# Expert phase of the feed-forward stage: pacing of weight loads from the Pool engine, and placement of the down-weight splits on ScalarE and VectorE

A Trainium2 kernel in raw Bass, reviewed for correctness before it was run.

## The reference

~~~python
import numpy as np
import jax
import jax.numpy as jnp
def _softmax(x, axis=-1):
    return jax.nn.softmax(x, axis=axis)
def _gelu(x):
    return jax.nn.gelu(x, approximate=True)
def _silu(x):
    return jax.nn.silu(x)
def _sigmoid(x):
    return jax.nn.sigmoid(x)
def _layernorm(x, axis=-1, eps=1e-05):
    m = jnp.mean(x, axis=axis, keepdims=True)
    v = jnp.var(x, axis=axis, keepdims=True)
    return (x - m) / jnp.sqrt(v + eps)
def _scatter_add(tgt, idx, src, axis=0):
    return tgt.at[idx].add(src)
def _segment_sum(src, seg, n):
    return jax.ops.segment_sum(src, seg, n)
kernel_name = 'mk_macaron_d1_jaxref_r8_9a9d88'
def setup_inputs(seed: int=0):
    np.random.seed(seed)
    _w = jnp.asarray
    def _L0_attn_setup():
        import jax, jax.numpy as jnp
        import numpy as np
        B, T, C = (2, 256, 256)
        NH, NKV, HD = (16, 8, 32)
        SOFTCAP = 50.0
        ROPE_BASE = 10000.0
        def _rotate_half(x):
            x1, x2 = (x[..., :x.shape[-1] // 2], x[..., x.shape[-1] // 2:])
            return jnp.concatenate((-x2, x1), axis=-1)
        def _rope_cos_sin(t, head_dim, dtype):
            inv_freq = 1.0 / ROPE_BASE ** (jnp.arange(0, head_dim, 2, dtype=jnp.int32).astype(jnp.float32) / head_dim)
            pos = jnp.arange(t, dtype=jnp.float32)
            freqs = pos[:, None] * inv_freq[None, :]
            emb = jnp.concatenate((freqs, freqs), axis=-1)
            return (jnp.cos(emb).astype(dtype)[None, None], jnp.sin(emb).astype(dtype)[None, None])
        key = jax.random.key(seed)
        ks = jax.random.split(key, 5)
        s = 0.02
        return {'X': jax.random.normal(ks[0], (B, T, C), dtype=jnp.float32), 'Wq': jax.random.normal(ks[1], (C, NH * HD), dtype=jnp.float32) * s, 'Wk': jax.random.normal(ks[2], (C, NKV * HD), dtype=jnp.float32) * s, 'Wv': jax.random.normal(ks[3], (C, NKV * HD), dtype=jnp.float32) * s, 'Wo': jax.random.normal(ks[4], (NH * HD, C), dtype=jnp.float32) * s}
    _L0_attn_in = _L0_attn_setup()
    def _L0_ffn_setup():
        import jax, jax.numpy as jnp
        import numpy as np
        B, S, H = (2, 256, 256)
        E, K, F = (32, 4, 176)
        FS = 704
        EPS = 1e-06
        CAP = 128
        key = jax.random.key(seed)
        ks = jax.random.split(key, 10)
        s = 0.02
        return {'hidden_states': jax.random.normal(ks[0], (B, S, H), jnp.float32), 'w_norm': 1.0 + 0.02 * jax.random.normal(ks[1], (H,), jnp.float32), 'w_router': s * jax.random.normal(ks[2], (H, E), jnp.float32), 'w_gate': s * jax.random.normal(ks[3], (E, H, F), jnp.float32), 'w_up': s * jax.random.normal(ks[4], (E, H, F), jnp.float32), 'w_down': s * jax.random.normal(ks[5], (E, F, H), jnp.float32), 'sw_gate': s * jax.random.normal(ks[6], (H, FS), jnp.float32), 'sw_up': s * jax.random.normal(ks[7], (H, FS), jnp.float32), 'sw_down': s * jax.random.normal(ks[8], (FS, H), jnp.float32), 'w_shared_gate': s * jax.random.normal(ks[9], (H, 1), jnp.float32)}
    _L0_ffn_in = _L0_ffn_setup()
    _d = {'L0_attn_X': _L0_attn_in['X'], 'L0_attn_Wq': _L0_attn_in['Wq'], 'L0_attn_Wk': _L0_attn_in['Wk'], 'L0_attn_Wv': _L0_attn_in['Wv'], 'L0_attn_Wo': _L0_attn_in['Wo'], 'L0_ffn_w_norm': _L0_ffn_in['w_norm'], 'L0_ffn_w_router': _L0_ffn_in['w_router'], 'L0_ffn_w_gate': _L0_ffn_in['w_gate'], 'L0_ffn_w_up': _L0_ffn_in['w_up'], 'L0_ffn_w_down': _L0_ffn_in['w_down'], 'L0_ffn_sw_gate': _L0_ffn_in['sw_gate'], 'L0_ffn_sw_up': _L0_ffn_in['sw_up'], 'L0_ffn_sw_down': _L0_ffn_in['sw_down'], 'L0_ffn_w_shared_gate': _L0_ffn_in['w_shared_gate']}
    _x0 = _d['L0_attn_X']
    _d['L0_attn_X'] = jax.random.normal(jax.random.fold_in(jax.random.key(seed), 1), (16, 256, 256), dtype=_x0.dtype)
    del _x0
    return _d
def reference(L0_attn_X, L0_attn_Wq, L0_attn_Wk, L0_attn_Wv, L0_attn_Wo, L0_ffn_w_norm, L0_ffn_w_router, L0_ffn_w_gate, L0_ffn_w_up, L0_ffn_w_down, L0_ffn_sw_gate, L0_ffn_sw_up, L0_ffn_sw_down, L0_ffn_w_shared_gate):
    def _L0_attn_ref(X, Wq, Wk, Wv, Wo):
        import jax, jax.numpy as jnp
        import numpy as np
        B, T, C = (2, 256, 256)
        NH, NKV, HD = (16, 8, 32)
        SOFTCAP = 50.0
        ROPE_BASE = 10000.0
        def _rotate_half(x):
            x1, x2 = (x[..., :x.shape[-1] // 2], x[..., x.shape[-1] // 2:])
            return jnp.concatenate((-x2, x1), axis=-1)
        def _rope_cos_sin(t, head_dim, dtype):
            inv_freq = 1.0 / ROPE_BASE ** (jnp.arange(0, head_dim, 2, dtype=jnp.int32).astype(jnp.float32) / head_dim)
            pos = jnp.arange(t, dtype=jnp.float32)
            freqs = pos[:, None] * inv_freq[None, :]
            emb = jnp.concatenate((freqs, freqs), axis=-1)
            return (jnp.cos(emb).astype(dtype)[None, None], jnp.sin(emb).astype(dtype)[None, None])
        b, t, c = X.shape
        n_rep = NH // NKV
        q = (X @ Wq).reshape(b, t, NH, HD).transpose(0, 2, 1, 3)
        k = (X @ Wk).reshape(b, t, NKV, HD).transpose(0, 2, 1, 3)
        v = (X @ Wv).reshape(b, t, NKV, HD).transpose(0, 2, 1, 3)
        cos, sin = _rope_cos_sin(t, HD, X.dtype)
        q = q * cos + _rotate_half(q) * sin
        k = k * cos + _rotate_half(k) * sin
        k = jnp.repeat(k, n_rep, axis=1)
        v = jnp.repeat(v, n_rep, axis=1)
        scale = 256.0 ** (-0.5)
        att = jnp.einsum('bhqd,bhkd->bhqk', q, k) * scale
        att = SOFTCAP * jnp.tanh(att / SOFTCAP)
        causal = jnp.tril(jnp.ones((t, t), dtype=bool))
        att = jnp.where(causal[None, None], att, -jnp.inf)
        att = jax.nn.softmax(att, axis=-1)
        y = jnp.einsum('bhqk,bhkd->bhqd', att, v)
        y = y.transpose(0, 2, 1, 3).reshape(b, t, NH * HD)
        return y @ Wo
    def _L0_ffn_ref(hidden_states, w_norm, w_router, w_gate, w_up, w_down, sw_gate, sw_up, sw_down, w_shared_gate):
        import jax, jax.numpy as jnp
        import numpy as np
        B, S, H = (2, 256, 256)
        E, K, F = (32, 4, 176)
        FS = 704
        EPS = 1e-06
        CAP = 128
        inp = hidden_states
        xf = inp.astype(jnp.float32)
        var = jnp.mean(xf * xf, axis=-1, keepdims=True)
        x = (w_norm * (xf * jax.lax.rsqrt(var + EPS))).astype(inp.dtype)
        Bq, Sq, Hq = x.shape
        x = x.reshape(-1, Hq)
        T = Bq * Sq
        logits = x @ w_router
        probs = jax.nn.softmax(logits.astype(jnp.float32), axis=-1)
        w_topk, sel = jax.lax.top_k(probs, K)
        w_topk = w_topk.astype(x.dtype)
        flat_e = sel.reshape(-1)
        order = jnp.argsort(flat_e)
        sorted_e = flat_e[order]
        counts = jnp.zeros((E,), jnp.int32).at[flat_e].add(1)
        starts = jnp.cumsum(counts) - counts
        pos = jnp.arange(T * K) - starts[sorted_e]
        tok = order // K
        valid = pos < CAP
        dest = jnp.where(valid, pos, CAP)
        buf = jnp.zeros((E, CAP + 1, Hq), x.dtype).at[sorted_e, dest].set(x[tok])
        buf = buf[:, :CAP]
        g = jnp.einsum('ech,ehf->ecf', buf, w_gate)
        u = jnp.einsum('ech,ehf->ecf', buf, w_up)
        y = jnp.einsum('ecf,efh->ech', jax.nn.silu(g) * u, w_down)
        wv = w_topk.reshape(-1)[order] * valid.astype(x.dtype)
        gath = y[sorted_e, jnp.minimum(pos, CAP - 1)]
        out = jnp.zeros((T, Hq), x.dtype).at[tok].add(gath * wv[:, None])
        sh = jax.nn.silu(x @ sw_gate) * (x @ sw_up) @ sw_down
        sh = jax.nn.sigmoid(x @ w_shared_gate) * sh
        out = out + sh
        return inp + out.reshape(Bq, Sq, Hq)
    x = L0_attn_X
    x = x + 0.5 * _L0_ffn_ref(_layernorm(x, axis=-1), L0_ffn_w_norm, L0_ffn_w_router, L0_ffn_w_gate, L0_ffn_w_up, L0_ffn_w_down, L0_ffn_sw_gate, L0_ffn_sw_up, L0_ffn_sw_down, L0_ffn_w_shared_gate)
    x = x + _L0_attn_ref(_layernorm(x, axis=-1), L0_attn_Wq, L0_attn_Wk, L0_attn_Wv, L0_attn_Wo)
    x = x + 0.5 * _L0_ffn_ref(_layernorm(x, axis=-1), L0_ffn_w_norm, L0_ffn_w_router, L0_ffn_w_gate, L0_ffn_w_up, L0_ffn_w_down, L0_ffn_sw_gate, L0_ffn_sw_up, L0_ffn_sw_down, L0_ffn_w_shared_gate)
    return x
_drawn_inputs = setup_inputs
def setup_inputs(seed=0):
    import zlib
    import numpy as np
    out = dict(_drawn_inputs(seed))
    spreads = {}
    factors = {'L0_attn_Wq': 8.0,
     'L0_attn_Wk': 8.0,
     'L0_attn_Wv': 3.769,
     'L0_attn_Wo': 3.772,
     'L0_ffn_w_norm': 8.0,
     'L0_ffn_w_router': 8.0,
     'L0_ffn_w_gate': 8.0,
     'L0_ffn_w_up': 8.0,
     'L0_ffn_w_down': 8.0,
     'L0_ffn_sw_gate': 6.956,
     'L0_ffn_sw_up': 6.87,
     'L0_ffn_sw_down': 6.856,
     'L0_ffn_w_shared_gate': 8.0}
    for name, (base, spread) in spreads.items():
        noise = np.random.default_rng([zlib.crc32(name.encode()), seed]).standard_normal(out[name].shape)
        drawn = base * np.exp(spread * noise) if base else spread * noise
        out[name] = jnp.asarray(drawn.astype(out[name].dtype))
    for name, factor in factors.items():
        out[name] = (out[name] * factor).astype(out[name].dtype)
    return out
~~~

## The kernel before

This version passed the check below.

Parts that the change does not touch are left out, as marked.

~~~python
from contextlib import ExitStack
import numpy as np
import concourse.bass as bass
from concourse import mybir
P = 128
F32 = mybir.dt.float32
F32R = mybir.dt.float32r
BF16 = mybir.dt.bfloat16
I32 = mybir.dt.int32
U32 = mybir.dt.uint32
ALU = mybir.AluOpType
ACT = mybir.ActivationFunctionType
AX = mybir.AxisListType
SEQS, SEQ, C = 16, 256, 256
T = SEQS * SEQ
KC = C // P
HEADS, KV_HEADS, HD = 16, 8, 32
REP = HEADS // KV_HEADS
E, TOPK, FE = 32, 4, 176
FS = 704
CAP = 128
LN_EPS, RMS_EPS = 1e-5, 1e-6
BLK = 512
NB = T // BLK
TJ = BLK // P
MT = 6
LAST = FS - 5 * P
GU = 2 * MT - 1
RW = E + 2
PAD = P
UNDERFLOW = -104.0
SOFTCAP = 50.0
QK_SCALE = 256.0 ** -0.5
FD = FE // 2
HELD_W = 4
HELD_D = 3
HELD_ROWS = 6
HELD_Y = 4
HELD_X = 4
ZW = C + E
HELD_F = 3
STORES = (2,) * (HELD_X - 1) + (TJ, 1)
LAST_ORDER = (2, 3, 0, 1)
TILES = T // P
WARM = 36
# ... lines 46 to 55 left out
def wait_apart(engine, sem, value, marks):
    engine.wait_ge(sem, value)
    engine.sem_inc(marks, 1)
def split_matmul(nc, out, w_hi, w_lo, x_hi, x_lo, first, last):
    nc.tensor.matmul(out, w_hi, x_hi, start=first, stop=False)
    nc.tensor.matmul(out, w_lo, x_hi, start=False, stop=False)
    return nc.tensor.matmul(out, w_hi, x_lo, start=False, stop=last)
class SharedWeights:
# ... lines 64 to 89 left out
    def load_up(self, sp):
        sp.dma_start(self.up[:], self.ins["sw_up"].rearrange("(k p) f -> p k f", p=P)).then_inc(self.up_loaded, 16)
    def load_down(self, sp):
        sp.dma_start(self.down[:, 0:MT - 1, :], self.ins["sw_down"][0:(MT - 1) * P, :].rearrange("(c p) n -> p c n", p=P)
                     ).then_inc(self.down_loaded, 16)
        for at in (slice(0, LAST), slice(LAST, P)):
            sp.dma_start(self.down[at, MT - 1, :], self.ins["sw_down"][(MT - 1) * P:FS, :]).then_inc(self.down_loaded, 16)
    def high_gate_up(self, act, first, behind):
        for n in range(first, behind):
# ... lines 99 to 101 left out
            act.copy(hi, raw).then_inc(self.hi_made, 1)
    def high_down(self, pool):
        pool.wait_ge(self.down_loaded, 48)
        pool.tensor_copy(self.m.down_hi[:], self.down[:]).then_inc(self.down_hi_made, 1)
    def low_gate_up(self, dve, first, behind):
        for n in range(first, behind):
            hi, lo, raw = self.gu_splits[n]
            dve.wait_ge(self.hi_made, n + 1)
            dve.tensor_tensor(lo, raw, hi.bitcast(F32), ALU.subtract).then_inc(self.lo_made, 1)
    def low_down(self, dve):
        dve.wait_ge(self.down_hi_made, 1)
        for hi, lo, raw in self.down_splits:
# ... lines 114 to 231 left out
def setup(nc, m, ins, front, weights, scratch, sem):
# ... lines 233 to 245 left out
    def on_sync(sp):
# ... lines 247 to 257 left out
        weights.load_up(sp)
        weights.load_down(sp)
        sp.wait_ge(made, 2)
        for rows in (m.z_rows, m.acc1, m.acc2):
# ... lines 262 to 319 left out
def ffn(nc, m, tag, acc, front, ins, attention_next=False):
    ctx = ExitStack()
    with ctx:
        def sb(name, shape, dt, scope=ctx):
            return scope.enter_context(nc.sbuf_tensor(f"{name}_{tag}", shape, dt))
        def psum(name, shape):
            return ctx.enter_context(nc.psum_tensor(f"{name}_{tag}", shape, F32))
        signals = []
        begun = {}
        def sem(name, total=0):
            if name not in m.shared:
                m.shared[name] = (nc.alloc_semaphore(name=name), total)
# ... lines 332 to 341 left out
        ROUTES = ((0, 1, 2), (2, 3, 4), (4, 5, 6), (6, 7, None))
        MERGED = 4
        LEAD = 16
        EARLY = 3
        HALVES, THIRDS = 2, 3
        PIECES = GU * HALVES + TJ * THIRDS
        LAST_PIECE = (NB - MERGED) * PIECES
        COMBINED = NB - 1
        SPLITS_FROM = LEAD + 5 * E // 2
        COMBINE_AT = [LAST_PIECE - 12, LAST_PIECE - 9, LAST_PIECE - 7]
        x = front.x
        x_hi = sb("x_hi", [P, HELD_X - 1, KC, BLK], F32R)
        x_lo = sb("x_lo", [P, HELD_X - 1, KC, BLK], F32R)
        gathered_rows = sb("rows", [P, HELD_ROWS, ZW], F32)
        slots = sb("slots", [P, E], I32)
        start = sb("start", [P, E8], F32)
        end = sb("end", [P, E8], F32)
        local = sb("local", [P, 2, 4], F32)
        token = sb("token", [P, 2, 4], F32)
        sb("apart", [P, E8 * P], mybir.dt.uint8)
        weights, attention_weights = None, None
        with ExitStack() as until_routed:
            z = sb("z", [P, 2, TJ, C], F32, until_routed)
            x_hi_fourth = sb("x_hi_fourth", [P, KC, BLK], F32R, until_routed)
            x_lo_fourth = sb("x_lo_fourth", [P, KC, BLK], F32R, until_routed)
            base_fourth = sb("base_fourth", [P, TJ, C], F32, until_routed)
            probs = sb("probs", [P, 2, TJ, E], F32, until_routed)
            if attention_next:
                weights = SharedWeights(nc, m, ins, lambda name, shape, dt: sb(name, shape, dt, until_routed), sem)
        in_tile = sb("in_tile", [P, E8, P], BF16)
        below = sb("below", [P, 2, 4, P - 1], BF16)
        with ExitStack() as until_listed:
            to_end = sb("to_end", [P, E8, P], BF16, until_listed)
        silu_e = sb("silu_e", [P, 2, FE], F32)
        prod = sb("prod", [P, 2, FE], F32)
        xT = sb("xT", [P, 2, KC, CAP], F32)
        prodT_hi = sb("prodT_hi", [FD, 2, CAP], F32R)
        prodT_lo = sb("prodT_lo", [FD, 2, CAP], F32R)
        w_down = sb("w_down", [FD, HELD_D, 2, C], F32)
        w_down_hi = sb("w_down_hi", [FD, 2, 2, C], F32R)
        w_down_lo = sb("w_down_lo", [FD, 2, 2, C], F32R)
        if attention_next:
            attention_weights = AttentionWeights(nc, m, ins, sb, sem)
        w_gu = sb("w_gu", [P, HELD_W, 2, KC, FE], F32)
        half_gate = sb("half_gate", [P, NB, TJ], F32)
        base = sb("base", [P, HELD_X, TJ, C], F32)
        if attention_next:
            attention_weights.q = sb("raw_q", [P, KC, HEADS * HD], F32)
            attention_weights.list_splits()
        x_hi_third = sb("x_hi_third", [P, KC, BLK], F32R)
        x_lo_third = sb("x_lo_third", [P, KC, BLK], F32R)
        warm = sb("warm", [P, 1], F32)
        logitsT = sb("logitsT", [P, BLK], F32)
        row_max = sb("row_max", [P, TJ], F32)
        d = sb("d", [P, TJ, E], F32)
        top = sb("top", [P, TJ, 8], F32)
        top_at = sb("top_at", [P, TJ, 8], U32)
        top_f = sb("top_f", [P, TOPK, TJ], F32)
        chosen = sb("chosen", [P, TJ * TOPK, E], BF16)
        exps = sb("exps", [P, TJ, E], F32)
        gate_in = sb("gate_in", [P, TJ], F32)
        exp_gate = sb("exp_gate", [P, TJ], F32)
        total = sb("total", [P, TJ], F32)
        inv_total = sb("inv_total", [P, TJ], F32)
        gate_den = sb("gate_den", [P, TJ], F32)
        counts = sb("counts", [P, 2, P], BF16)
        silu = sb("silu", [P, 2, BLK], F32)
        act_gu = sb("act_gu", [P, 2, BLK], F32)
        a_hi = sb("a_hi", [P, MT, BLK], F32R)
        a_lo = sb("a_lo", [P, MT - 1, BLK], F32R)
        rank = sb("rank", [P, E8, P], BF16)
        absent = sb("absent", [P, 2, 4], F32)
        begin = setup(nc, m, ins, front, weights, act_gu, sem) if attention_next else None
        spare = w_gu[:].rearrange("p n a k f -> p (n a k f)")[:, 0:2 * TJ * C].rearrange("p (q j c) -> p q j c", q=2, j=TJ)
        x_hi = [x_hi[:, n] for n in range(HELD_X - 1)] + [x_hi_third[:], x_hi_fourth[:]]
        x_lo = [x_lo[:, n] for n in range(HELD_X - 1)] + [x_lo_third[:], x_lo_fourth[:]]
        y = base[:, HELD_X - 1]
        base = [base[:, n] for n in range(HELD_X)] + [base_fourth[:]]
        back = [x[:, 0], x[:, 1], spare[:, 0], spare[:, 1]]
        zT = [psum(f"zT{k}", [P, BLK]) for k in range(KC)]
        small = psum("small", [P, BLK])
        logits = small[:, 0:TJ * RW].rearrange("p (j e) -> p j e", e=RW)
        upto = small[:, 256:256 + P]
        starts = small[:, 0:E8]
        gu = [psum(f"gu{n}", [P, BLK]) for n in range(3)]
        down = [psum(f"down{n}", [P, 2, C]) for n in range(2)]
        xT_ps = zT[0][:, 0:KC * CAP].rearrange("p (k c) -> p k c", k=KC)
        gu_ps = zT[1][:, 0:2 * FE].rearrange("p (a f) -> p a f", a=2)
        y_ps = gu[2][:, 0:C]
        prodT_ps = gu[2][0:FD, C:].rearrange("p (k c) -> p k c", k=2)
        z_ready = sem("z_ready", TJ * NB)
        base_ready = sem("base_ready", TJ * NB)
        z_stored = [sem(f"z_stored{n}", 16 * (NB // 2)) for n in range(2)]
        probs_stored = [sem(f"probs_stored{n}", 16 * (NB // 2)) for n in range(2)]
# ... lines 436 to 441 left out
        top_ready = sem("top_ready", NB)
        chosen_ready = sem("chosen_ready", NB)
        exps_ready = sem("exps_ready", 2 * NB)
        warmed = sem("warmed", NB)
        probs_ready = sem("probs_ready", NB)
        pos_ready = sem("pos_ready", NB)
        counted = sem("counted", NB)
        counts_stored = [sem(f"counts_stored{n}", 16 * (NB // 2)) for n in range(2)]
        rank_loaded = sem("rank_loaded", 16 * 4)
        starts_ready = sem("starts_ready", 1)
        list_step = sem("list_step", 3 + 2 * (E // 4))
        in_tile_ready = sem("in_tile_ready", 1)
        listed_ready = sem("listed_ready", E // 4)
        lists_ready = sem("lists_ready", E // 4)
        gu_ready = sem("gu_ready", GU * NB)
        silu_ready = sem("silu_ready", MT * NB)
        prod_ready = sem("prod_ready", MT * NB)
        a_hi_ready = sem("a_hi_ready", MT * NB)
        a_lo_ready = sem("a_lo_ready", MT * NB)
        down_ready = sem("down_ready", 2 * (NB - 1) + TJ)
        out_ready = sem("out_ready", TJ * NB)
        out_stored = [sem(f"out_stored{n}", 16 * STORES[n]) for n in range(HELD_X + 1)]
        base_stored = sem("base_stored", 16 * (NB - MERGED))
        reloaded = [sem(f"reloaded{n}", 16) for n in range(NB - MERGED)]
        combined = sem("combined", COMBINED - MERGED)
        w_gu_loaded = [sem(f"w_gu_loaded{n}", 32 * (E // HELD_W)) for n in range(HELD_W)]
        w_down_loaded = [sem(f"w_down_loaded{n}", 16 * len(range(n, E, HELD_D))) for n in range(HELD_D)]
        w_down_hi_made = sem("w_down_hi_made", E)
        w_down_lo_made = sem("w_down_lo_made", E)
        gathered = [sem(f"gathered{n}", 16 * len(range(n, E, HELD_ROWS))) for n in range(HELD_ROWS)]
        xT_ready = sem("xT_ready", E)
        xT_copied = sem("xT_copied", E)
        gu_done = sem("gu_done", E)
        silu_done = sem("silu_done", E)
        prod_done = sem("prod_done", E)
        prodT_ready = sem("prodT_ready", E)
        prodT_hi_ready = sem("prodT_hi_ready", E)
        prodT_lo_ready = sem("prodT_lo_ready", E)
        y_ready = sem("y_ready", E)
        y_scaled = sem("y_scaled", E)
        added = sem("added", 16 * E)
        weights_due = sem("weights_due", E)
        def block_rows(dram, b):
            return dram[b * BLK:(b + 1) * BLK, :].rearrange("(j p) c -> p j c", p=P)
        def held(b):
            return {MERGED - 1: HELD_X, NB - 1: HELD_X - 1}.get(b, b % HELD_X)
        def down_bank(b, j):
            if b < NB - 1:
                return down[j // 2][:, j % 2, :]
            return (down[0][:, 0, :], down[1][:, 0, :], gu[2][:, 0:C], small[:, 0:C])[j]
        def gu_bank(b, c):
            return gu[c % 3] if b < MERGED else gu[c % 2]
        def listed(r):
            bank = gu[2] if r == 1 else small
            return bank[:].rearrange("p (n t) -> p n t", t=P)
        def piece_of(p):
            return MERGED + p // PIECES, p % PIECES
        def pieces_beside(e):
            first = LEAD + 2 * e + e // 2
            return range(first, first + 2 + e % 2)
        behind_experts = pieces_beside(E - 1)[-1] + 1
        def product_at(i):
            if i == GU * HALVES - 1:
                return MT - 1
            return (i - 3) // 4 if i < GU * HALVES and i % 4 == 3 else None
        pe, act, dve = nc.tensor, nc.scalar, nc.vector
        def turn(r):
            at_least(pe, lT_taken, r)
            for j in range(TJ):
                reached(pe, z_ready, TJ * r + j + 1)
                for k in range(KC):
                    last = nc.tensor.transpose(zT[k][:, j * P:(j + 1) * P], z[:, r % 2, j, k * P:(k + 1) * P], m.ident[:])
                    if j == TJ - 1:
                        last.then_inc(zT_ready, 1)
        def first_router():
            for k in range(KC):
                reached(pe, hi_ready, k + 1)
                nc.tensor.matmul(down[0][:].rearrange("p j c -> p (j c)"), m.router_hi[:, k, :], x_hi[0][:, k, :],
                                 start=k == 0, stop=False)
                nc.tensor.matmul(down[0][:].rearrange("p j c -> p (j c)"), m.router_lo[:, k, :], x_hi[0][:, k, :],
                                 start=False, stop=False)
            for k in range(KC):
                reached(pe, lo_ready, k + 1)
# ... lines 525 to 558 left out
        def on_sync(sp, before, following):
# ... lines 560 to 595 left out
            def load_gate_up(e):
                for half, name in enumerate(("w_gate", "w_up")):
                    sp.dma_start(w_gu[:, e % HELD_W, half, :, :], ins[name][e].rearrange("(p k) f -> p k f", k=KC)
                                 ).then_inc(w_gu_loaded[e % HELD_W], 16)
            def load_down(e):
                at_least(sp, w_down_lo_made, e - HELD_D + 1)
                sp.dma_start(w_down[:, e % HELD_D, :, :], ins["w_down"][e].rearrange("(p k) n -> p k n", k=2)
                             ).then_inc(w_down_loaded[e % HELD_D], 16)
            def slot(b, f, r, s):
                if s is not None:
                    load_x(s + 1)
                store_counts(f)
                store_probs(f)
                if b > 0:
                    store_base(b + 3)
                if s is not None:
                    if s + 2 < NB:
                        load_x(s + 2)
                    store_z(s)
                if r == NB - 1:
                    for e in range(EARLY):
                        load_gate_up(e)
                store_counts(r)
                if r == NB - 1:
                    load_ranks()
                if s is not None and s + 1 < NB:
                    store_z(s + 1)
                store_probs(r)
                store_out(b)
            if begin:
                begin.on_sync(sp)
                load_x(2)
            store_z(0)
            store_z(1)
            if before:
                before.wait_stored(sp)
            if attention_weights:
                attention_weights.load_tables(sp)
            for b in range(MERGED):
                slot(b, *ROUTES[b])
            store_base(NB - 1)
            reached(sp, out_stored[HELD_X], 16)
            for q in range(2):
                reached(sp, z_stored[q], 16 * (NB // 2))
                reached(sp, probs_stored[q], 16 * (NB // 2))
            load_down(0)
            load_down(1)
            reached(sp, gathered[1], 16)
            load_down(2)
            load_gate_up(EARLY)
            for e in range(HELD_W, E):
                reached(sp, weights_due, e - HELD_W + 1)
                reached(sp, gu_done, e - HELD_W + 1)
                load_gate_up(e)
                load_down(e - 1)
            reached(sp, weights_due, E - HELD_D)
            load_down(E - 1)
            if attention_weights:
                attention_weights.load_projections(sp)
            reached(sp, added, 16 * E)
            if following:
                for b in range(2):
                    following.load_norm(sp, b)
            for b in range(MERGED, NB):
                reload(b)
            if following:
                for b in range(2, following.held):
                    following.load_norm(sp, b)
            for b in range(MERGED, COMBINED):
                store_out(b)
            for n in range(TJ):
                store_last(n)
            for n in range(HELD_X):
                reached(sp, out_stored[n], 16 * STORES[n])
            if following:
                sp.sem_inc(following.ffn_stored, 1)
        def on_gpsimd(pool, before, following):
            def make_base(r):
                q = r % HELD_F
                reached(pool, front.base_scales_ready, r + 1)
                if MERGED <= r < NB - 1:
                    reached(pool, out_stored[held(r)], 16)
                for j in range(TJ):
                    pool.tensor_scalar(base[held(r)][:, j, :], front.blocks[q][:, j, :], front.base_scale[:, q, j:j + 1],
                                       front.base_shift[:, q, j:j + 1], ALU.mult, ALU.add).then_inc(base_ready, 1)
            def gather(e):
                n = e % HELD_ROWS
                reached(pool, lists_ready, e // 4 + 1)
                at_least(pool, y_scaled, e - HELD_ROWS + 1)
                pool.indirect_dma_start(
                    out=gathered_rows[:, n, :], out_offset=None, in_=m.z_rows,
                    in_offset=bass.IndirectOffsetOnAxis(ap=slots[:, e:e + 1], axis=0),
                    bounds_check=last_row, oob_is_err=False).then_inc(gathered[n], 16)
            def add(e):
                at_least(pool, added, 16 * e)
                reached(pool, y_scaled, e + 1)
                pool.indirect_dma_start(
                    out=acc, out_offset=bass.IndirectOffsetOnAxis(ap=slots[:, e:e + 1], axis=0),
                    in_=y[:, e % HELD_Y, :], in_offset=None, compute_op=ALU.add,
                    bounds_check=last_row, oob_is_err=True).then_inc(added, 16)
            last_row = pool.to_reg(T + PAD - 1)
            if begin:
                begin.on_gpsimd(pool)
            if before:
                before.last_output(pool)
                make_base(0)
                make_base(1)
                front.scales(pool, 2)
                make_base(2)
            else:
                make_base(0)
                front.scales(pool, 1)
                weights.high_down(pool)
                make_base(1)
                front.scales(pool, 2)
                make_base(2)
            for r in range(3, NB - 2):
                front.scales(pool, r)
                make_base(r)
            for r in range(NB - 2, NB):
                front.scales(pool, r)
            for r in range(NB - 2, NB):
                make_base(r)
            for q in range(2):
                reached(pool, z_stored[q], 16 * (NB // 2))
                reached(pool, probs_stored[q], 16 * (NB // 2))
            if begin:
                begin.rows_cleared(pool)
            for e in range(HELD_ROWS):
                gather(e)
            for b in range(MERGED):
                reached(pool, out_stored[held(b)], 16)
            reached(pool, base_stored, 16 * (NB - MERGED))
            for e in range(E):
                add(e)
                if e + HELD_ROWS < E:
                    gather(e + HELD_ROWS)
                pool.sem_inc(weights_due, 1)
        def on_tensor(pe, before, following):
            def turn_logits(r):
                reached(pe, lT_taken, r + 1)
                at_least(pe, counted, r)
                for j in range(TJ):
                    last = nc.tensor.transpose(logits[:, j, :], logitsT[0:RW, j * P:(j + 1) * P], m.ident[0:RW, 0:RW])
                last.then_inc(logits_ready, 1)
            def count(r):
                reached(pe, chosen_ready, r + 1)
                for k in range(TOPK):
                    last = nc.tensor.matmul(upto[:], chosen[:, k * TJ:(k + 1) * TJ, :].rearrange("p j e -> p (j e)"),
                                            m.upto[:], start=k == 0, stop=k == TOPK - 1)
                last.then_inc(pos_ready, 1)
            def tile_starts():
                reached(pe, counted, NB)
                reached(pe, rank_loaded, 16 * 4)
                nc.tensor.matmul(starts, m.earlier[:], rank[:, :, P - 1], start=True, stop=True).then_inc(starts_ready, 1)
            def find(r):
                reached(pe, in_tile_ready, 1)
                at_least(pe, lists_ready, r if r > 2 else r - 1)
                for n in range(4):
                    g, e = divmod(r * 4 + n, E8)
                    at = slice(g * TILES, (g + 1) * TILES)
                    last = nc.tensor.matmul(listed(r)[:, n, :], in_tile[at, e, :], rank[at, e, :], start=True, stop=True)
                last.then_inc(listed_ready, 1)
            def gate_up(b, c, k):
                if k == 0:
                    if weights and b == 0:
                        reached(pe, weights.lo_made, c + 1 if c < GU - 1 else GU + 1)
                    behind = 3 if b < MERGED else 2
                    if c < behind:
                        at_least(pe, prod_ready, MT * b)
                    elif (c - behind) % 2 == 0:
                        reached(pe, silu_ready, b * MT + (c - behind) // 2 + 1)
                    else:
                        reached(pe, prod_ready, b * MT + (c - behind) // 2 + 1)
                last = split_matmul(nc, gu_bank(b, c)[:], m.gu_hi[:, k, c, :], m.gu_lo[:, k, c, :],
                                    x_hi[held(b)][:, k, :], x_lo[held(b)][:, k, :], k == 0, k == KC - 1)
                if k == KC - 1:
                    last.then_inc(gu_ready, 1)
            def down_proj(b, j, mts):
# ... lines 775 to 883 left out
            def gate_up_expert(e):
                n = e % HELD_W
                reached(pe, w_gu_loaded[n], 32 * (e // HELD_W + 1))
                at_least(pe, prod_done, e)
                reached(pe, xT_copied, e + 1)
# ... lines 889 to 941 left out
        def on_scalar(act, before, following):
# ... lines 943 to 1055 left out
                nc.scalar.activation(silu_e[:, e % 2, :], gu_ps[:, 0, :], ACT.Silu).then_inc(silu_done, 1)
            def high_products(e):
                reached(act, prodT_ready, e + 1)
                at_least(act, y_ready, e)
                nc.scalar.copy(prodT_hi[:], prodT_ps).then_inc(prodT_hi_ready, 1)
            def high_down(e):
                reached(act, w_down_loaded[e % HELD_D], 16 * (e // HELD_D + 1))
                at_least(act, y_ready, e - 1)
                nc.scalar.copy(w_down_hi[:, e % 2], w_down[:, e % HELD_D]).then_inc(w_down_hi_made, 1)
            def scale(e):
                if e == 0:
                    reached(act, base_stored, 16 * (NB - MERGED))
                reached(act, y_ready, e + 1)
                at_least(act, added, 16 * (e - HELD_Y + 1))
                nc.scalar.activation(y[:, e % HELD_Y, :], y_ps, ACT.Copy,
                                     scale=gathered_rows[:, e % HELD_ROWS, C + e:C + e + 1]).then_inc(y_scaled, 1)
            if before:
                slot_behind(*ROUTES[0])
            else:
                begin.on_scalar(act)
                make_z(0)
                weights.high_gate_up(act, 0, 1)
                x_hi_parts(0)
                weights.high_gate_up(act, 1, 4)
                take_logits(0)
                make_z(1)
                weights.high_gate_up(act, 4, 6)
                first_slot(*ROUTES[0])
            for b in range(1, MERGED):
                slot(b, *ROUTES[b])
            for p in range(0, LEAD):
                followup(p)
            for e in range(E):
                if e == 1:
                    scale(0)
                silu_expert(e)
                if e > 1:
                    scale(e - 1)
                first_piece, *later_pieces = pieces_beside(e)
                followup(first_piece)
                high_products(e)
                high_down(e)
                for p in later_pieces:
                    followup(p)
            for p in range(behind_experts, LAST_PIECE + 1):
                followup(p)
                if p == behind_experts:
                    scale(E - 1)
                n = p - SPLITS_FROM
                if attention_weights and 0 <= n < len(attention_weights.splits):
                    attention_weights.high_part(act, n)
                if following:
                    following.scalar_beside(act, LAST_PIECE - p)
        def on_vector(dve, before, following):
            def step(ins_, apart=False):
                front.step(dve, ins_, apart)
            def statistics(r):
                if r < NB:
                    front.statistics(dve, r)
            def top_experts(r):
                reached(dve, logits_ready, r + 1)
                at_least(dve, exps_ready, 2 * r)
                dve.tensor_scalar(gate_in[:], logits[:, :, E], -88.0, None, ALU.max)
                step(dve.reduce_max(row_max[:], logits[:, :, 0:E], AX.X))
                step(dve.tensor_tensor(d[:], logits[:, :, 0:E], row_max[:].unsqueeze(2).to_broadcast([P, TJ, E]),
                                       ALU.subtract))
                dve.tensor_scalar(d[:], d[:], UNDERFLOW, None, ALU.max).then_inc(top_ready, 1)
                reached(dve, top_ready, r + 1)
                for j in range(TJ):
                    ins_ = dve.max(top[:, j, :], d[:, j, :])
                step(ins_, apart=True)
                for j in range(TJ):
                    ins_ = dve.max_index(top_at[:, j, :], top[:, j, :], d[:, j, :])
                step(ins_)
                at_least(dve, pos_ready, r)
                step(dve.tensor_copy(top_f[:].rearrange("p k j -> p j k"), top_at[:, :, 0:TOPK]))
                dve.tensor_tensor(
                    chosen[:], m.iota_e[:].unsqueeze(1).to_broadcast([P, TJ * TOPK, E]),
                    top_f[:].rearrange("p k j -> p (k j)").unsqueeze(2).to_broadcast([P, TJ * TOPK, E]),
                    ALU.is_equal).then_inc(chosen_ready, 1)
            def weigh(r):
                reached(dve, exps_ready, 2 * (r + 1))
                at_least(dve, probs_stored[r % 2], 16 * (r // 2))
                step(dve.reduce_sum(total[:], exps[:], AX.X))
                step(dve.reciprocal(inv_total[:], total[:]))
                dve.scalar_tensor_tensor(out=probs[:, r % 2], in0=exps[:], scalar=0.5,
# ... lines 1142 to 1227 left out
            def first_slot(f, r, s):
# ... lines 1229 to 1239 left out
                product(0, 3)
                weights.low_down(dve)
                a_lo_part(0, 2)
                product(0, 4)
# ... lines 1244 to 1342 left out
                    if mt is not None:
                        product(b, mt)
                    if b < NB - 1:
                        ends = (GU * HALVES + 2 * THIRDS - 1, PIECES - 1)
                    else:
                        ends = (PIECES - 1, PIECES - 3)
                    for half in range(2):
                        if i == ends[half]:
                            outputs(b, half)
            def copy_rows(e):
                reached(dve, xT_ready, e + 1)
                at_least(dve, gu_done, e - 1)
                for k in range(KC):
                    last = dve.tensor_scalar(xT[:, e % 2, k, :], xT_ps[:, k, :], m.w_norm_pairs[:, k:k + 1], None,
                                             ALU.mult)
                last.then_inc(xT_copied, 1)
            def product_expert(e):
                reached(dve, silu_done, e + 1)
                at_least(dve, prodT_ready, e - 1)
                dve.tensor_tensor(prod[:, e % 2, :], silu_e[:, e % 2, :], gu_ps[:, 1, :], ALU.mult).then_inc(prod_done, 1)
            def low_products(e):
                reached(dve, prodT_hi_ready, e + 1)
                dve.tensor_tensor(prodT_lo[:], prodT_ps, prodT_hi[:].bitcast(F32), ALU.subtract).then_inc(prodT_lo_ready, 1)
            def low_down(e):
                reached(dve, w_down_hi_made, e + 1)
                dve.tensor_tensor(w_down_lo[:, e % 2], w_down[:, e % HELD_D], w_down_hi[:, e % 2].bitcast(F32), ALU.subtract
                                  ).then_inc(w_down_lo_made, 1)
            if before:
                slot_behind(*ROUTES[0])
            else:
                begin.on_vector(dve)
                statistics(1)
                weights.low_gate_up(dve, 0, 1)
                x_lo_parts(0)
                weights.low_gate_up(dve, 1, 4)
                first_slot(*ROUTES[0])
            for b in range(1, MERGED):
                slot(b, *ROUTES[b])
            lead()
            for e in range(E):
                lists = e < 12 and e % 2 == 1
                product_expert(e)
                if e + 1 < E:
                    copy_rows(e + 1)
                if lists:
                    list_places(2 + e // 2)
                first_piece, *later_pieces = pieces_beside(e)
                followup(first_piece)
                low_products(e)
                if lists:
                    list_tokens(2 + e // 2)
                low_down(e)
                for p in later_pieces:
                    followup(p)
            for p in range(behind_experts, LAST_PIECE + 2):
                followup(p)
                n = p - SPLITS_FROM
                if attention_weights and 0 <= n < len(attention_weights.splits):
                    attention_weights.low_part(dve, n)
                if following:
                    following.vector_beside(dve, LAST_PIECE - p)
                if p in COMBINE_AT:
                    combine(MERGED + COMBINE_AT.index(p))
        def two_banks_taken(pe):
            reached(pe, out_ready, TJ * (NB - 1) + TJ // 2)
        def all_banks_taken(pe):
            reached(pe, out_ready, TJ * NB)
        stage = Stage(signals)
        stage.on_sync, stage.on_gpsimd, stage.on_tensor = on_sync, on_gpsimd, on_tensor
        stage.on_scalar, stage.on_vector = on_scalar, on_vector
        stage.two_banks_taken, stage.all_banks_taken = two_banks_taken, all_banks_taken
        stage.turn, stage.make_z, stage.x_hi_parts, stage.x_lo_parts = turn, make_z, x_hi_parts, x_lo_parts
        stage.front, stage.input_split = front, input_split
        return stage
def attention(nc, m, src, dst, before):
    ctx = ExitStack()
    with ctx:
        def sb(name, shape, dt):
            return ctx.enter_context(nc.sbuf_tensor(f"{name}_at", shape, dt))
        def psum(name, shape):
            return ctx.enter_context(nc.psum_tensor(f"{name}_at", shape, F32))
        signals = []
        def sem(name):
            signals.append(nc.alloc_semaphore(name=f"{name}_at"))
            return signals[-1]
        QT = SEQ // P
        GROUPS = 2
        UNITS = GROUPS * QT
        PIECES = 3
        JH = 4
        PIECE_BANK = (1, 0, 0, 1)
        W = REP * SEQ
        HELD = 6
        turned = sb("turned", [P, PIECES, 2, SEQ], F32)
        by_cos = sb("by_cos", [P, PIECES, 2, SEQ], F32)
        by_sin = sb("by_sin", [P, PIECES, 2, SEQ], F32)
# ... lines 1439 to 1452 left out
        BLOCKS = W // HD
# ... lines 1454 to 1860 left out
        def wait_stored(sp):
            for n in range(HELD):
                sp.wait_ge(stored[n], 16 * len(range(n, SEQS, HELD)))
            sp.sem_inc(all_stored, 1)
        def sequences_stored(dve):
            dve.wait_ge(all_stored, 1)
# ... lines 1867 to 1994 left out
def build(nc, ins, out):
    m = Memory()
    ctx = ExitStack()
    with ctx:
        def sb(name, shape, dt):
            return ctx.enter_context(nc.sbuf_tensor(name, shape, dt))
# ... lines 2001 to 2026 left out
        m.z_rows = nc.dram_tensor("z_rows", [T + PAD, ZW], F32, kind="Internal").ap()
        m.counts = nc.dram_tensor("counts", [TILES, E, P], BF16, kind="Internal").ap()
        m.acc1 = nc.dram_tensor("acc1", [T + PAD, C], F32, kind="Internal").ap()
        m.x2 = nc.dram_tensor("x2", [T, C], F32, kind="Internal").ap()
# ... lines 2031 to 2055 left out
        def tools(stack, signals, tag):
            def sem(name):
                signals.append(nc.alloc_semaphore(name=f"{name}_{tag}"))
                return signals[-1]
            return lambda name, shape, dt: stack.enter_context(nc.sbuf_tensor(f"{name}_{tag}", shape, dt)), sem
# ... lines 2061 to 2072 left out
NAMES = {"X": "L0_attn_X", "Wq": "L0_attn_Wq", "Wk": "L0_attn_Wk", "Wv": "L0_attn_Wv", "Wo": "L0_attn_Wo",
# ... lines 2074 to 2076 left out
def rotary_tables():
    inv_freq = (np.float32(1.0) / np.float32(10000.0) ** (np.arange(0, HD, 2, dtype=np.float32) / np.float32(HD)))
    freqs = np.arange(SEQ, dtype=np.float32)[:, None] * inv_freq.astype(np.float32)[None, :]
    angle = np.tile(np.concatenate((freqs, freqs), axis=-1).T, (P // HD, 1))
    sign = np.tile(np.repeat(np.array([-1.0, 1.0], np.float32), HD // 2), P // HD)[:, None]
    return np.cos(angle).astype(np.float32), (np.sin(angle) * sign).astype(np.float32)
def kernel(**inputs):
# ... lines 2084 to 2089 left out
    ins = {name: nc.dram_tensor(f"in_{name}", a.shape, mybir.dt.from_np(a.dtype), kind="ExternalInput").ap()
           for name, a in arrays.items()}
    out = nc.dram_tensor("out", [T + PAD, C], F32, kind="ExternalOutput").ap()
# ... lines 2093 to 2096 left out
~~~

## The change

The change makes the Pool engine itself pace the expert weight loads. A tiny memset queued behind each accumulate-add raises `weights_due`, so the loads on the sync queue come after the add has been handed over, and only as many ticks are sent as there are loads to release. The down-weight load moves ahead of the wait for the gate/up buffer. The hi/lo split of the down weights moves behind the interleaved shared-expert pieces, to shorten the path from products to the expert's output.

~~~diff
--- before.py
+++ after.py
@@ -390,8 +390,9 @@
             attention_weights.list_splits()
         x_hi_third = sb("x_hi_third", [P, KC, BLK], F32R)
         x_lo_third = sb("x_lo_third", [P, KC, BLK], F32R)
         warm = sb("warm", [P, 1], F32)
+        tick = sb("tick", [1, 1], F32)
         logitsT = sb("logitsT", [P, BLK], F32)
         row_max = sb("row_max", [P, TJ], F32)
         d = sb("d", [P, TJ, E], F32)
         top = sb("top", [P, TJ, 8], F32)
@@ -479,9 +480,9 @@
         prodT_lo_ready = sem("prodT_lo_ready", E)
         y_ready = sem("y_ready", E)
         y_scaled = sem("y_scaled", E)
         added = sem("added", 16 * E)
-        weights_due = sem("weights_due", E)
+        weights_due = sem("weights_due", E - HELD_W)
         def block_rows(dram, b):
             return dram[b * BLK:(b + 1) * BLK, :].rearrange("(j p) c -> p j c", p=P)
         def held(b):
             return {MERGED - 1: HELD_X, NB - 1: HELD_X - 1}.get(b, b % HELD_X)
@@ -644,12 +645,11 @@
             load_down(2)
             load_gate_up(EARLY)
             for e in range(HELD_W, E):
                 reached(sp, weights_due, e - HELD_W + 1)
+                load_down(e - 1)
                 reached(sp, gu_done, e - HELD_W + 1)
                 load_gate_up(e)
-                load_down(e - 1)
-            reached(sp, weights_due, E - HELD_D)
             load_down(E - 1)
             if attention_weights:
                 attention_weights.load_projections(sp)
             reached(sp, added, 16 * E)
@@ -727,11 +727,12 @@
                 reached(pool, out_stored[held(b)], 16)
             reached(pool, base_stored, 16 * (NB - MERGED))
             for e in range(E):
                 add(e)
+                if e + HELD_W < E:
+                    pool.memset(tick[:], 0.0).then_inc(weights_due, 1)
                 if e + HELD_ROWS < E:
                     gather(e + HELD_ROWS)
-                pool.sem_inc(weights_due, 1)
         def on_tensor(pe, before, following):
             def turn_logits(r):
                 reached(pe, lT_taken, r + 1)
                 at_least(pe, counted, r)
@@ -1093,11 +1094,11 @@
                     scale(e - 1)
                 first_piece, *later_pieces = pieces_beside(e)
                 followup(first_piece)
                 high_products(e)
-                high_down(e)
                 for p in later_pieces:
                     followup(p)
+                high_down(e)
             for p in range(behind_experts, LAST_PIECE + 1):
                 followup(p)
                 if p == behind_experts:
                     scale(E - 1)
@@ -1380,8 +1381,10 @@
                 slot(b, *ROUTES[b])
             lead()
             for e in range(E):
                 lists = e < 12 and e % 2 == 1
+                if e > 0:
+                    low_down(e - 1)
                 product_expert(e)
                 if e + 1 < E:
                     copy_rows(e + 1)
                 if lists:
@@ -1390,11 +1393,11 @@
                 followup(first_piece)
                 low_products(e)
                 if lists:
                     list_tokens(2 + e // 2)
-                low_down(e)
                 for p in later_pieces:
                     followup(p)
+            low_down(E - 1)
             for p in range(behind_experts, LAST_PIECE + 2):
                 followup(p)
                 n = p - SPLITS_FROM
                 if attention_weights and 0 <= n < len(attention_weights.splits):
~~~

## The check

The check is the build for the chip, then a run in the instruction-level simulator with its race detector on. The run must end, and the outputs must be finite and agree with the reference within bounds. The ways it can end:

A. it passes
B. a data race: two accesses to the same memory (SBUF, PSUM or DRAM) that nothing orders, a PSUM bank conflict among them
C. a semaphore race: a wait that different increments can meet, or an increment or clear that is not ordered with a wait and can change what the wait sees
D. deadlock or hang: instructions wait on each other for ever, whether the build finds the cycle, the simulator stops, or the run times out
E. NaN or inf turns up in an output or on the way
F. wrong values: finite, but they differ from the reference by more than the check allows
G. a read of memory that was never written or still holds another tile's data, or an access out of bounds
H. the build refuses the kernel: no space, an operand or instruction that the hardware rules do not allow, or a check of the builder such as low-precision accumulation
I. the chip stops the program with an error

## The review, before the run

**Counts of `weights_due`.** The memset runs under `if e + HELD_W < E`, so e = 0..27 gives 28 increments. The shared total is `E - HELD_W` = 28. SP waits for `e - HELD_W + 1` with e = 4..31, so for 1..28. The removed wait for `E - HELD_D` = 29 would never have been met, so removing it is required. The second stage's offset of 28 is consistent.

**SP order.** In trip e, `load_down(e - 1)` waits for `w_down_lo_made` >= e-3, which means `low_down(e-4)`. VectorE now issues that at the start of its trip e-3, and it needs only `high_down(e-4)` at the end of ScalarE's trip e-4. Neither needs gate/up weights e, which SP loads afterwards. The tick for e-4 needs `scale(e-4)`, in ScalarE's trip e-3. The closing `load_down(31)` needs 29 low splits, and the 29th comes in VectorE's trip 29. No cycle is visible.

**`w_down` slots (3).** A slot is reloaded only after `low_down(e-3)`. That waits for `w_down_hi_made`, which in turn follows the load's semaphore. No slot has two loads in flight.

**`w_down_hi` and `w_down_lo` (2 slots).** `high_down(e)` still waits `at_least(act, y_ready, e - 1)`, so y of e-2 has read the slot. `low_down` inherits that order through `w_down_hi_made`. Each split is still made once per expert, with `low_down(E - 1)` after the loop.

**Deadlock with PE.** Expert e's output matmul now needs a split made after ScalarE and VectorE have followed the later pieces. This is safe if PE issues those pieces before the output matmul, or if the followups lag PE. `scale(e-1)` stands after `silu_expert(e)`, and the followup loops run to `LAST_PIECE + 1` and `LAST_PIECE + 2`. Both point to a late output matmul and lagging followups. PE's loop is not shown, so some risk stays.

**Space and layout.** `tick` adds four bytes per partition, beyond the region shared with `until_routed`. Later tensors shift slightly, and they stay aligned for fp32. Overflow, or a new overlap with the attention stage's tensors, is possible but unlikely.

**Numerics.** The arithmetic is unchanged. `tick` is never read, so it brings no NaN and no unwritten read.

**`tick` itself.** This place deserves the least trust. `pool.memset(tick[:], 0.0).then_inc(weights_due, 1)` writes the same four bytes 28 times per stage. For two neighbouring writes, Pool does this in between:
- `gather(e + HELD_ROWS)` waits for `lists_ready` and an older `y_scaled`.
- `add(e + 1)` waits for `added` >= 16(e+1). That is the completion of `add(e)`, which was issued before memset e.
- `add(e + 1)` also waits for `y_scaled` >= e+2, which ScalarE reaches with weights loaded long before.

None of these waits follows from completion of memset e. Its only signal is `weights_due`, and only SP waits for that. SP's resulting loads are for experts e+3 and e+4, too late to order memset e+1. The old `pool.sem_inc(weights_due, 1)` touched no memory and had no such question.

Program order on Pool is therefore all that separates the writes. On silicon the result is harmless, since the value is constant and one core owns partition 0. The Trainium skill's GPSIMD engine reference says that completion of a Pool instruction gates only what waits on its semaphore and does not hold back the next Pool instruction.

The surrounding code waits on its own engine where the same bytes recur. `make_base` waits for `base_scales_ready` after `front.scales(pool, r)`. The scratch tile `warm` appears to have a semaphore of its own, `warmed`. A detector that demands completion before the next conflicting write would report memset 1 against memset 0. It stays silent only if it accepts same-engine write after write. A wait on `weights_due` >= e before the memset, or one column per tick, would close this.

Chances: A 0.37, B 0.46, C 0.03, D 0.07, E 0.01, F 0.01, G 0.01, H 0.03, I 0.01.

Forecast: B.

## The result

The version failed with a data race.

~~~text
RaceCondition: Single-core race (core 0)
WRITE(tick_1) without proper synchronization with prior op WRITE(tick_1) which is Pool instruction #119, but this WRITE is only synchronized with Pool instructions through #111.
Prior Instruction I-944 :  PL Memset out=[dt.float32@tick_1_set:[[1, 1], [1, 1]]] mode=Const constant=0  update:S[weights_due]++1
Current Instruction I-951 :  PL Memset out=[dt.float32@tick_1_set:[[1, 1], [1, 1]]] mode=Const constant=0  update:S[weights_due]++1
~~~

## The repair

A later version passed the same check. Against the failing version:

~~~diff
--- before.py
+++ after.py
@@ -385,19 +385,19 @@
         w_gu = sb("w_gu", [P, HELD_W, 2, KC, FE], F32)
         half_gate = sb("half_gate", [P, NB, TJ], F32)
         base = sb("base", [P, HELD_X, TJ, C], F32)
         if attention_next:
             attention_weights.q = sb("raw_q", [P, KC, HEADS * HD], F32)
             attention_weights.list_splits()
         x_hi_third = sb("x_hi_third", [P, KC, BLK], F32R)
         x_lo_third = sb("x_lo_third", [P, KC, BLK], F32R)
         warm = sb("warm", [P, 1], F32)
-        tick = sb("tick", [1, 1], F32)
+        tick = sb("tick", [1, E], F32)
         logitsT = sb("logitsT", [P, BLK], F32)
         row_max = sb("row_max", [P, TJ], F32)
         d = sb("d", [P, TJ, E], F32)
         top = sb("top", [P, TJ, 8], F32)
         top_at = sb("top_at", [P, TJ, 8], U32)
         top_f = sb("top_f", [P, TOPK, TJ], F32)
         chosen = sb("chosen", [P, TJ * TOPK, E], BF16)
         exps = sb("exps", [P, TJ, E], F32)
         gate_in = sb("gate_in", [P, TJ], F32)
@@ -723,19 +723,19 @@
                 begin.rows_cleared(pool)
             for e in range(HELD_ROWS):
                 gather(e)
             for b in range(MERGED):
                 reached(pool, out_stored[held(b)], 16)
             reached(pool, base_stored, 16 * (NB - MERGED))
             for e in range(E):
                 add(e)
                 if e + HELD_W < E:
-                    pool.memset(tick[:], 0.0).then_inc(weights_due, 1)
+                    pool.memset(tick[:, e:e + 1], 0.0).then_inc(weights_due, 1)
                 if e + HELD_ROWS < E:
                     gather(e + HELD_ROWS)
         def on_tensor(pe, before, following):
             def turn_logits(r):
                 reached(pe, lT_taken, r + 1)
                 at_least(pe, counted, r)
                 for j in range(TJ):
                     last = nc.tensor.transpose(logits[:, j, :], logitsT[0:RW, j * P:(j + 1) * P], m.ident[0:RW, 0:RW])
                 last.then_inc(logits_ready, 1)
~~~

## Which parts matter

Each of these was run through the same check:

- only the part of the repair at lines 394 to 394 (from `tick = sb("tick", [1, 1], F32)`) of the failing version: failed with a data race, as before
- only the part of the repair at lines 732 to 732 (from `pool.memset(tick[:], 0.0).then_inc(weights_due, 1)`) of the failing version: was refused by the build ("IndexError: slice (Some(1), Some(2), None) for dimension 1 is out of range [0, 1] for [1, 1] /   line 2072, in build: run(ffn_before, middle, last) /   line 2043, in run: @block.gpsimd")

## Why

**The fault.** The change adds one scratch tensor of a single element, `tick = sb("tick", [1, 1], F32)`. In every trip of Pool's expert loop up to e = 27 it then runs `pool.memset(tick[:], 0.0).then_inc(weights_due, 1)`. All 28 memsets of a stage write the same four bytes. The line it replaces, `pool.sem_inc(weights_due, 1)`, touched no memory, so the earlier version had no such pair of accesses.

**Why nothing orders the writes.** A memset announces its completion only through `weights_due`, and in the lines shown only SP waits for that, in `reached(sp, weights_due, e - HELD_W + 1)`. Between memset e and memset e+1, Pool runs these waits:

- `gather(e + HELD_ROWS)`, while it is still issued, waits for `lists_ready` and for an older `y_scaled`.
- `add(e + 1)` waits for `added` to reach 16·(e+1), which reports the completion of `add(e)`, issued before memset e.
- `add(e + 1)` also waits for `y_scaled` to reach e+2, which comes from ScalarE.

What SP does with tick e+1 is to load down weights e+3 and gate/up weights e+4. Those feed later experts, so no chain through SP returns to Pool before memset e+1.

**The message.** It names two writes of `tick_1`, both Pool memsets that update `weights_due`, I-944 and I-951. The earlier is Pool instruction #119. The later is "only synchronized with Pool instructions through #111". In the detector's account, the waits before the later memset therefore cover Pool instructions only up to a point eight before the earlier memset. Program order on Pool is not taken as completion here. That says nothing of every engine: on TensorE, `split_matmul` writes one output three times with no wait between, in versions that pass.

**The repair.** It has two parts. The tensor becomes `tick = sb("tick", [1, E], F32)`, and the write becomes `pool.memset(tick[:, e:e + 1], 0.0)`. Columns 0 to 27 of 32 are used, each once in a stage. Two memsets of a stage no longer share a byte, so there is no conflict left to order. This removes the conflict itself; it adds no wait and leaves the pacing through `weights_due` as it was.

**The parts.** Both lines are needed:

- With only the wider tensor, the check fails with a data race as before, because `tick[:]` still names the whole tensor and every memset overwrites all of it.
- With only the column slice, the build refuses the slice from 1 to 2 on dimension 1 of a `[1, 1]` tensor. Column 0 at e = 0 is the only legal one.

**What has nothing to do with it.** The repair leaves all other lines of the change alone, and the repaired version passes. That clears the total `E - HELD_W`, the removed wait for `E - HELD_D`, the earlier `load_down(e - 1)`, the later `high_down(e)`, and `low_down(e - 1)` at the head of VectorE's trip.

**What is not settled.** The message does not say which trips I-944 and I-951 belong to, nor which wait accounts for #111. A Pool wait for `weights_due` to reach e before memset e, with the one-element tensor kept, would also order the writes. That is not run, and it would make Pool wait for its own previous tick.

## On a chip

The race itself should do no harm on a chip: every memset writes the same 0.0, no line shown reads `tick`, and its single partition belongs to one Q7 core. This rests on the code and on the Trainium skill's GPSIMD engine reference, which gives each core its own 16 partitions and has it finish its share of one instruction before starting the next. No run on a chip is shown.

## The review in hindsight

The review forecast B and named the failing line and the kind of pair, two Pool memsets of `tick`; the message does not confirm that they are memsets 0 and 1. The deciding step was to list every Pool wait between two neighbouring memsets and to ask of each whether it follows from the earlier memset's completion: "None of these waits follows from completion of memset e." The comparison with the old `pool.sem_inc(weights_due, 1)`, which touched no memory, showed that the hazard was new.

Its cure of "one column per tick" is what the repair does. Its other cure, a wait on `weights_due`, is not run.

The remaining doubt was whether the detector accepts a same-engine write after write, and this kept A at 0.37. The support offered there was thin. "The scratch tile `warm` appears to have a semaphore of its own" was an inference from names. Stronger evidence was printed: in `top_experts`, VectorE raises `top_ready` on its write of `d` and at once runs `reached(dve, top_ready, r + 1)` before reading `d`. The kernel there waits on its own engine for its own write. That is a read after a write, so it suggests the rule for two writes without proving it.

The other suspicions came to nothing: the counts of `weights_due`, the `w_down` slots, the PE order and the space for `tick` gave no trouble in the repaired version.

## What to carry to other kernels

When a semaphore increment that touched no memory is replaced by a small dummy instruction, treat its dummy output as a real buffer: ask who wrote those bytes last and which wait proves that write complete. The check run here did not count program order on Pool as such proof, even for two writes of the same constant. Give each dummy write its own bytes, and change the declaration and the index together, since either alone failed here.
